# A change to a kernel

A Trainium2 kernel in raw Bass. Each change is traced through the code before it is run; then its result is given, and at the end why.

## The inputs

From the reference program:

~~~python
kernel_name = 'mk_xattn_ffn_d1_seqx_r2_6088c4'
~~~

The reference program's inputs, by name, type and shape:

~~~text
x: float32 [2, 2048, 512]
ctx_1024: float32 [2, 128, 512]
mask_Bx1xSxS2_fk0: float32 [2, 1, 2048, 128]
L0_xattn_wq_w: float32 [512, 512]
L0_xattn_wq_b: float32 [512]
L0_xattn_wk_w: float32 [512, 512]
L0_xattn_wk_b: float32 [512]
L0_xattn_wv_w: float32 [512, 512]
L0_xattn_wv_b: float32 [512]
L0_xattn_wo_w: float32 [512, 512]
L0_xattn_wo_b: float32 [512]
L0_ffn_w_freq_real: float32 [512, 512]
L0_ffn_w_freq_imag: float32 [512, 512]
L0_ffn_bias: float32 [512]
~~~

## The kernel

This version passes the check below.

~~~python
from contextlib import ExitStack
import concourse.bass as bass
from concourse import mybir
ALU = mybir.AluOpType
ACT = mybir.ActivationFunctionType
AX = mybir.AxisListType
F32 = mybir.dt.float32
F32R = mybir.dt.float32r
F16 = mybir.dt.float16
D = 512
NB = 2
S = 2048
KEYS = 128
CH = 256
NC = NB * S // CH
NS = 4 * NC
V0, V1 = -14, NS + 16
NEG = 1e9
MASK_SCALE = 1e-9 / 32.0 ** 0.5 / 8.0
EPS = 1e-5
NX = 6
NM = 3
NZ = 3
NO = 6
SQ = 8.0
SO = 16.0
def plan():
    fills, slots, held = [], {}, []
    early = {
        -10: [("CT", 0), ("CT", 1)],
        -9: [("K", 0)],
        -8: [("K", 1)],
        -4: [("V", 0)], -3: [("V", 1)],
        -2: [("U", 0)], 0: [("U", 1)], 1: [("U", 2)], 2: [("U", 3)], 3: [("M", 0)], 4: [("M", 1)], 5: [("M", 2)], 7: [("M", 3)],
    }
    for v in range(V0, V1):
        c, r = divmod(v, 4)
        mid = {
            0: [("WO", c - 2, 0)],
            1: [("WO", c - 2, 1)],
            2: [("FF", c - 3, 0)],
            3: [("FF", c - 3, 1)],
        }[r]
        mid = [f for f in mid if 0 <= f[1] < NC] + early.get(v, [])
        late = {0: [("Q", c + 1, 1)], 2: [("Q", c + 2, 0)]}.get(r, [])
        late = [f for f in late if 0 <= f[1] < NC]
        base = len(fills)
        fills += mid + late
        mids = list(range(base, base + len(mid)))
        lates = list(range(base + len(mid), len(fills)))
        items = []
        if 0 <= v - 2 < NS:
            items += [("PT", v - 2, 0), ("PT", v - 2, 1)]
        items += [("G", n) for n in mids]
        if 0 <= v + 1 < NS:
            items += [("S", v + 1, 0), ("S", v + 1, 1)]
        if 0 <= v - 3 < NS:
            items += [("PV", v - 3)]
        items += [("G", n) for n in lates]
        slots[v] = (items, held, mids)
        held = lates
    return fills, slots
def stats_slot(c, t):
    return (-12, -9, -5)[c] if c < 3 else 4 * (c - 4) + 3 + t
def norm_slot(c):
    return (-11, -8, -4)[c] if c < 3 else 4 * (c - 3) + 1
def turn_slot(c):
    return norm_slot(c) + 1
def build(nc, x, ctx_in, mask, wq, bq, wk, bk, wv, bv, wo, bo, lparts, tables, bf, eye, out):
    fills, slots = plan()
    at = {f: n for n, f in enumerate(fills)}
    with ExitStack() as stack:
        def sem(name):
            return stack.enter_context(nc.semaphore(name))
        base = 16512
        top = nc.sbuf_usable_end
        stack.enter_context(nc.sbuf_tensor("arena", [128, (top - base) // 4 - 16], F32))
        pos = [base]
        def sb(name, shape, dt, where=None):
            n = 2 if dt == F16 else 4
            for s in shape[1:]:
                n *= s
            n = (n + 31) // 32 * 32
            a = pos[0] if where is None else where
            if where is None:
                pos[0] += n
            assert a + n <= top, (name, a + n, top)
            return nc.alloc_sbuf_tensor_at(name, shape, dt, offset=a), a
        xs, _ = sb("xs", [128, NX, 2, D], F32)
        xn, _ = sb("xn", [128, 2, D], F32)
        xnh, _ = sb("xnh", [128, 2, D], F16)
        xnl, _ = sb("xnl", [128, 2, D], F16)
        xth, _ = sb("xth", [128, 2, 2, 4, 128], F16)
        xtl, _ = sb("xtl", [128, 2, 2, 4, 128], F16)
        wqh, _ = sb("wqh", [128, 4, D], F16)
        wql, _ = sb("wql", [128, 4, D], F16)
        woh, _ = sb("woh", [128, 4, D], F16)
        wol, _ = sb("wol", [128, 4, D], F16)
        mh, _ = sb("mh", [128, 4, D], F16)
        ml, _ = sb("ml", [128, 4, D], F16)
        qh, _ = sb("qh", [128, 2, 4, CH], F16)
        ql, _ = sb("ql", [128, 2, 4, CH], F16)
        qs0, _ = sb("qs0", [128, 4, 4, CH], F16)
        qs1, a_qs1 = sb("qs1", [128, 4, 4, CH], F16)
        qs = [qs0, qs1]
        ks, _ = sb("ks", [128, 4, 4, NB, KEYS], F16)
        vs, _ = sb("vs", [128, NB, D], F32)
        ident, _ = sb("ident", [128, 128], F32)
        ms, _ = sb("ms", [128, NM, 2, KEYS], F32)
        zs, a_zs = sb("zs", [128, NZ, 2, 4, KEYS], F32)
        pt, a_pt = sb("pt", [128, 2, 4, CH], F32)
        rec, _ = sb("rec", [128, 2, CH], F32)
        rzb, _ = sb("rzb", [128, 2, 8, 32], F32)
        cn, _ = sb("cn", [128, 2, CH], F32)
        ch, a_ch = sb("ch", [128, 2, 4, CH], F16)
        cl, _ = sb("cl", [128, 2, 4, CH], F16)
        x1, _ = sb("x1", [128, NO, D], F32)
        x1n, _ = sb("x1n", [128, 2, D], F32)
        x1nh, _ = sb("x1nh", [128, 2, D], F16)
        x1nl, _ = sb("x1nl", [128, 2, D], F16)
        x1h, _ = sb("x1h", [128, 2, 4, 128], F16)
        x1l, _ = sb("x1l", [128, 2, 4, 128], F16)
        assert pos[0] == a_ch + 32768
        tb, _ = sb("tb", [128, 4, D], F32)
        bob, _ = sb("bob", [128, D], F32)
        bfb, _ = sb("bfb", [128, D], F32)
        bqc, _ = sb("bqc", [128, 4], F32)
        bkc, _ = sb("bkc", [128, 4], F32)
        half, _ = sb("half", [128, 2], F32)
        st1, _ = sb("st1", [128, 2, 6], F32)
        ag1, _ = sb("ag1", [128, 2, 2, 2], F32)
        sm1, _ = sb("sm1", [128, 2, 3, 2], F32)
        st2, _ = sb("st2", [128, 2, 6], F32)
        ag2, _ = sb("ag2", [128, 2, 2], F32)
        sm2, _ = sb("sm2", [128, 2, 4], F32)
        nmin, _ = sb("nmin", [128, 4, 8], F32)
        nbias, _ = sb("nbias", [128, 4, 8], F32)
        zsum, _ = sb("zsum", [128, 4, 8], F32)
        rz, _ = sb("rz", [128, 4, 8], F32)
        us, a_us = sb("us", [128, 4, D], F32)
        wvs, a_wv = sb("wvs", [128, 4, D], F32)
        wks, _ = sb("wks", [128, 4, D], F32, a_zs)
        cxs, _ = sb("cxs", [128, NB, D], F32, a_zs + 8192)
        bvb, _ = sb("bvb", [128, D], F32, a_pt + 4096)
        cxt, _ = sb("cxt", [128, NB, 4, KEYS], F32, a_pt)
        kh, _ = sb("kh", [128, 4, NB, KEYS], F16, a_qs1)
        kl, _ = sb("kl", [128, 4, NB, KEYS], F16, a_qs1 + 2048)
        lp, _ = sb("lp", [128, 16, 512], F32, a_ch)
        wqs, _ = sb("wqs", [128, 4, D], F32, a_us)
        wos, _ = sb("wos", [128, 4, D], F32, a_wv)
        bank = [stack.enter_context(nc.psum_tensor(f"bank{i}", [128, 512], F32)) for i in range(8)]
        A, PB, CX, G = bank[0:2], bank[2:4], bank[4], bank[5:8]
        d_x = [sem(f"d_x{i}") for i in range(NX)]
        d_m = [sem(f"d_m{i}") for i in range(NM)]
        d_q = [sem(f"d_q{i}") for i in range(2)]
        d_o = [sem(f"d_o{i}") for i in range(NO)]
        d_eye, d_cx, d_wk, d_wv, d_wo, d_bb = (sem(f"d_{n}") for n in ("eye", "cx", "wk", "wv", "wo", "bb"))
        d_wq = [sem(f"d_wq{i}") for i in range(2)]
        d_b, d_bv, d_tb, d_ks = (sem(f"d_{n}") for n in ("b", "bv", "tb", "ks"))
        d_lp = [sem(f"d_lp{i}") for i in range(4)]
        d_t1 = [sem(f"d_t1{i}") for i in range(2)]
        d_t2 = [sem(f"d_t2{i}") for i in range(2)]
        g_done, sc_done, pt_done, pv_done = (sem(n) for n in ("g_done", "sc_done", "pt_done", "pv_done"))
        g_hi, ex_done, pt_copied, ch_done = (sem(n) for n in ("g_hi", "ex_done", "pt_copied", "ch_done"))
        w_hi, rc_done = sem("w_hi"), sem("rc_done")
        h1_done, h2_done = sem("h1_done"), sem("h2_done")
        g_free, tt_done, eq_done, mn_done = (sem(n) for n in ("g_free", "tt_done", "eq_done", "mn_done"))
        rz_done, cn_done, s1_done, a1_done, s2_done, a2_done, w_lo = (
            sem(n) for n in ("rz_done", "cn_done", "s1_done", "a1_done", "s2_done", "a2_done", "w_lo"))
        l2_done = sem("l2_done")
        p_l1 = sem("p_l1")
        p_const, p_ms, p_nb, p_cl, p_n1, p_xb, p_n2, p_x1b, p_sm, p_l, p_rz = (
            sem(n) for n in ("p_const", "p_ms", "p_nb", "p_cl", "p_n1", "p_xb", "p_n2", "p_x1b", "p_sm", "p_l", "p_rz"))
        hi_count = {}
        for n, f in enumerate(fills):
            if f[0] in ("Q", "M", "K"):
                hi_count[n] = len(hi_count) + 1
        def tile_of(c, t):
            return 2 * c + t
        x_d = x.rearrange("b (c t p) d -> p (b c) t d", t=2, p=128)
        m_d = mask.rearrange("b o (c t p) k -> p (b o c) t k", t=2, p=128)
        o_d = out.rearrange("b (n p) d -> p (b n) d", p=128)
        def w_view(w):
            return w.rearrange("(k p) n -> p k n", p=128)
        block = stack.enter_context(nc.Block())
        @block.sync
        def _(sp):
            def load_x(c):
                if c >= NX:
                    sp.wait_ge(g_free, at["WO", c - NX, 1] + 1)
                sp.dma_start(xs[:, c % NX], x_d[:, c]).then_inc(d_x[c % NX], 16)
            def load_mask(c):
                if c >= NM:
                    sp.wait_ge(tt_done, 2 * (4 * (c - NM) + 3) + 2)
                sp.dma_start(ms[:, c % NM], m_d[:, c]).then_inc(d_m[c % NM], 16)
            def stack_q(c):
                sp.wait_ge(g_free, at["Q", c, 1] + 1)
                if c == 1:
                    sp.wait_ge(d_ks, 12 * 16)
                if c >= 2:
                    sp.wait_ge(sc_done, 2 * (4 * (c - 2) + 3) + 2)
                for j in range(4):
                    for k, src in enumerate((qh, ql, qh)):
                        sp.dma_start(qs[c % 2][32 * k:32 * k + 32, :, j, :],
                                     src[32 * j:32 * j + 32, c % 2, :, :]).then_inc(d_q[c % 2], 16)
            def turn_xn(c):
                sp.wait_ge(h1_done, c + 1)
                sp.wait_ge(p_l1, 2 * c + 2)
                if c >= 2:
                    sp.wait_ge(g_done, at["Q", c - 2, 1] + 1)
                for src, dst in ((xnh, xth), (xnl, xtl)):
                    sp.dma_start_transpose(dst[:, c % 2].rearrange("p t k n -> p (t k) n"),
                                           src[:].rearrange("p t d -> p (t d)")).then_inc(d_t1[c % 2], 16)
            def turn_x1n(c, t):
                n = tile_of(c, t)
                sp.wait_ge(l2_done, n + 1)
                if c >= 1:
                    sp.wait_ge(g_done, at["FF", c - 1, t] + 1)
                for src, dst in ((x1nh, x1h), (x1nl, x1l)):
                    sp.dma_start_transpose(dst[:, t], src[:, t]).then_inc(d_t2[t], 16)
            def store(c, t):
                n = tile_of(c, t)
                sp.wait_ge(g_free, at["FF", c, t] + 1)
                sp.dma_start(o_d[:, n], x1[:, n % NO, :]).then_inc(d_o[n % NO], 16)
            def load_parts(i):
                sp.dma_start(lp[:, 4 * i:4 * i + 4, :], lparts[:, 4 * i:4 * i + 4, :]).then_inc(d_lp[i], 16)
            sp.dma_start(cxs[:], ctx_in.rearrange("b k d -> k b d")).then_inc(d_cx, 16)
            sp.dma_start(ident[:], eye).then_inc(d_eye, 16)
            sp.dma_start(wks[:], w_view(wk)).then_inc(d_wk, 16)
            load_x(0)
            sp.dma_start(bqc[:], bq).then_inc(d_b, 16)
            sp.dma_start(bkc[:], bk).then_inc(d_b, 16)
            for i in range(2):
                sp.dma_start(wqs[:, 2 * i:2 * i + 2], w_view(wq)[:, 2 * i:2 * i + 2]).then_inc(d_wq[i], 16)
            load_x(1)
            sp.dma_start(bvb[:], bv.rearrange("(o n) -> o n", o=1).broadcast_to([128, D])).then_inc(d_bv, 16)
            sp.dma_start(bob[:], bo.rearrange("(o n) -> o n", o=1).broadcast_to([128, D])).then_inc(d_bb, 16)
            sp.dma_start(bfb[:], bf.rearrange("(o n) -> o n", o=1).broadcast_to([128, D])).then_inc(d_bb, 16)
            sp.dma_start(wvs[:], w_view(wv)).then_inc(d_wv, 16)
            load_mask(0)
            load_x(2)
            load_parts(0)
            load_parts(1)
            sp.dma_start(tb[:], tables).then_inc(d_tb, 16)
            load_parts(2)
            turn_xn(0)
            sp.wait_ge(g_free, at["K", 1] + 1)
            for j in range(4):
                for k, src in enumerate((kh, kh, kl)):
                    sp.dma_start(ks[32 * k:32 * k + 32, :, j, :, :].rearrange("p g b k -> p g (b k)"),
                                 src[32 * j:32 * j + 32].rearrange("p g b k -> p g (b k)")).then_inc(d_ks, 16)
            for v in range(V0, V1):
                c, r = divmod(v, 4)
                if r == 3 and 0 <= c - 2 < NC:
                    turn_x1n(c - 2, 0)
                if r == 0 and 0 <= c - 3 < NC:
                    turn_x1n(c - 3, 1)
                if r == 1 and 0 <= c + 1 < NC:
                    stack_q(c + 1)
                for a in range(1, NC):
                    if turn_slot(a) + 1 == v:
                        turn_xn(a)
                if v == 0:
                    sp.wait_ge(g_done, at["V", 1] + 1)
                    sp.dma_start(wos[:], w_view(wo)).then_inc(d_wo, 16)
                if r == 2 and 3 <= c + 4 < NC:
                    load_x(c + 4)
                if v == -2:
                    load_parts(3)
                if r == 0 and 1 <= c + 1 < NC:
                    load_mask(c + 1)
                if r == 3 and 0 <= c - 3 < NC:
                    store(c - 3, 0)
                if r == 0 and 0 <= c - 4 < NC:
                    store(c - 4, 1)
            for i in range(NO):
                sp.wait_ge(d_o[i], 16 * len(range(i, 2 * NC, NO)))
        @block.tensor
        def _(pe):
            def split_mm(o, pairs):
                mm = []
                for (h, l), (m, n) in pairs:
                    mm += [(h, m), (h, n), (l, m)]
                for i, (a, b) in enumerate(mm):
                    last = pe.matmul(o, a, b, start=(i == 0), stop=(i == len(mm) - 1))
                return last
            def full_mm(o, pairs):
                for i, (a, b) in enumerate(pairs):
                    last = pe.matmul(o, a, b, start=(i == 0), stop=(i == len(pairs) - 1))
                return last
            def fill(n):
                kind, c, *rest = fills[n]
                f = rest[0] if rest else 0
                o = G[n % 3]
                if n >= 3:
                    pe.wait_ge(g_free, n - 2)
                if kind == "CT":
                    if c == 0:
                        pe.wait_ge(d_eye, 16)
                        pe.wait_ge(d_cx, 16)
                    for k in range(4):
                        last = pe.transpose(o[:, 128 * k:128 * k + 128], cxs[:, c, 128 * k:128 * k + 128], ident[:])
                elif kind == "K":
                    pe.wait_ge(d_wk, 16)
                    pe.wait_ge(g_free, at["CT", 1] + 1)
                    for i in range(2):
                        g = 2 * c + i
                        last = full_mm(o[:, 256 * i:256 * i + 256],
                                       [(wks[:, k, 128 * g:128 * g + 128], cxt[:, :, k, :]) for k in range(4)])
                elif kind == "V":
                    pe.wait_ge(d_wv, 16)
                    last = full_mm(o[:], [(cxt[:, c, k, :], wvs[:, k, :]) for k in range(4)])
                elif kind == "U":
                    pe.wait_ge(p_l, 6 if c < 2 else 12)
                    pe.wait_ge(d_tb, 16)
                    u, dt = divmod(c, 2)
                    pairs = []
                    for part in range(2):
                        for k in range(2):
                            lhs = lp[:, 4 * (2 * u + part), 256 * k + 128 * dt:256 * k + 128 * dt + 128]
                            pairs.append((lhs, tb[:, 2 * part + k, :]))
                    last = full_mm(o[:], pairs)
                elif kind == "M":
                    pe.wait_ge(g_free, at["U", 3] + 1)
                    last = full_mm(o[:], [(us[:, k, 128 * c:128 * c + 128], tb[:, k, :]) for k in range(4)])
                elif kind == "Q":
                    pe.wait_ge(w_lo, 2)
                    pe.wait_ge(d_t1[c % 2], 32 * (c // 2 + 1))
                    for i in range(2):
                        g = slice(128 * (2 * f + i), 128 * (2 * f + i) + 128)
                        last = split_mm(o[:, 256 * i:256 * i + 256].rearrange("p (t n) -> p t n", t=2),
                                        [((wqh[:, k, g], wql[:, k, g]), (xth[:, c % 2, :, k, :], xtl[:, c % 2, :, k, :]))
                                         for k in range(4)])
                elif kind == "WO":
                    pe.wait_ge(w_lo, 4)
                    pe.wait_ge(ch_done, 4 * c + 4)
                    pe.wait_ge(p_cl, 4 * c + 4)
                    g = slice(128 * f, 128 * f + 128)
                    last = split_mm(o[:], [((ch[:, c % 2, k, g], cl[:, c % 2, k, g]), (woh[:, k, :], wol[:, k, :]))
                                           for k in range(4)])
                elif kind == "FF":
                    pe.wait_ge(g_free, at["M", 3] + 1)
                    pe.wait_ge(d_t2[f], 32 * (c + 1))
                    last = split_mm(o[:], [((x1h[:, f, k, :], x1l[:, f, k, :]), (mh[:, k, :], ml[:, k, :]))
                                           for k in range(4)])
                last.then_inc(g_done, 1)
            def scores(s, t):
                n = 2 * s + t
                c, g = divmod(s, 4)
                if s == 0:
                    pe.wait_ge(d_ks, 12 * 16)
                if g == 0:
                    pe.wait_ge(d_q[c % 2], 12 * 16 * (c // 2 + 1))
                if n >= 2:
                    pe.wait_ge(tt_done, n - 1)
                for j in range(4):
                    last = pe.matmul(A[n % 2][:, 128 * j:128 * j + 128], qs[c % 2][0:96, g, j, 128 * t:128 * t + 128],
                                     ks[0:96, g, j, c // (NC // NB), :], start=True, stop=True)
                last.then_inc(sc_done, 1)
            def turn(s, f):
                n = 2 * s + f
                pe.wait_ge(ex_done, s + 1)
                if n >= 2:
                    pe.wait_ge(pt_copied, n - 1)
                for i in range(2):
                    for t in range(2):
                        a = 256 * i + 128 * t
                        last = pe.transpose(PB[f][:, a:a + 128], zs[:, s % NZ, t, 2 * f + i, :], ident[:])
                last.then_inc(pt_done, 1)
            def weigh(s):
                c, g = divmod(s, 4)
                b = c // (NC // NB)
                pe.wait_ge(pt_copied, 2 * s + 2)
                if s >= 1:
                    pe.wait_ge(cn_done, s)
                else:
                    pe.wait_ge(g_free, at["V", 1] + 1)
                pe.wait_ge(p_rz, s + 1)
                for t in range(2):
                    pe.transpose(CX[:, 256 + 128 * t:384 + 128 * t],
                                 rzb[:, s % 2, 4 * t:4 * t + 4, :], ident[:])
                for j in range(4):
                    h = 32 * (4 * g + j)
                    last = pe.matmul(CX[32 * j:32 * j + 32, 0:256], vs[:, b, h:h + 32],
                                     pt[:, s % 2, j, :], start=True, stop=True)
                last.then_inc(pv_done, 1)
            for v in range(V0, V1):
                for item in slots[v][0]:
                    if item[0] == "S":
                        scores(*item[1:])
                    elif item[0] == "G":
                        fill(item[1])
                    elif item[0] == "PT":
                        turn(*item[1:])
                    else:
                        weigh(item[1])
        @block.scalar
        def _(act):
            def hi(n):
                if n not in hi_count:
                    return
                kind, c, *rest = fills[n]
                f = rest[0] if rest else 0
                src = G[n % 3]
                act.wait_ge(g_done, n + 1)
                if kind == "M":
                    last = act.activation(mh[:, c, :], src[:], ACT.Identity, scale=SO)
                elif kind == "K":
                    if c == 0:
                        act.wait_ge(d_b, 2 * 16)
                    for i in range(2):
                        g = 2 * c + i
                        last = act.activation(kh[:, g], src[:, 256 * i:256 * i + 256].rearrange(
                            "p (b k) -> p b k", b=NB), ACT.Identity, bias=bkc[:, g:g + 1])
                elif kind == "Q":
                    if c == 0:
                        act.wait_ge(p_const, 2)
                    if f == 0 and c >= 2:
                        act.wait_ge(d_q[c % 2], 12 * 16 * (c // 2))
                    for i in range(2):
                        g = 2 * f + i
                        last = act.activation(qh[:, c % 2, g, :], src[:, 256 * i:256 * i + 256], ACT.Identity,
                                              bias=bqc[:, g:g + 1])
                last.then_inc(g_hi, 1)
            def norm_hi1(c):
                act.wait_ge(p_n1, 2 * c + 2)
                if c >= 1:
                    act.wait_ge(d_t1[(c - 1) % 2], 32 * ((c - 1) // 2 + 1))
                act.copy(xnh[:], xn[:]).then_inc(h1_done, 1)
            def norm_hi2(c, t):
                n = tile_of(c, t)
                act.wait_ge(p_n2, n + 1)
                if c >= 1:
                    act.wait_ge(d_t2[t], 32 * c)
                act.copy(x1nh[:, t], x1n[:, t]).then_inc(h2_done, 1)
            def exps(s, t):
                if t == 0:
                    act.wait_ge(p_nb, s + 1)
                for j in range(4):
                    z = zs[:, s % NZ, t, j, :]
                    i = 4 * t + j
                    last = act.activation(z, z, ACT.Exp, bias=nbias[:, s % 4, i:i + 1], scale=-NEG,
                                          accum_out=zsum[:, s % 4, i:i + 1])
                if t == 1:
                    last.then_inc(ex_done, 1)
            def copy_pt(s, f):
                act.wait_ge(pt_done, 2 * s + f + 1)
                if f == 0 and s >= 2:
                    act.wait_ge(pv_done, s - 1)
                act.copy(pt[:, s % 2, 2 * f:2 * f + 2, :], PB[f][:]).then_inc(pt_copied, 1)
            def copy_rec(s):
                act.wait_ge(pv_done, s + 1)
                act.copy(rec[:, s % 2, :], CX[:, 256:512]).then_inc(rc_done, 1)
            def ctx_hi(s):
                c, g = divmod(s, 4)
                act.wait_ge(cn_done, s + 1)
                if g == 0 and c >= 2:
                    act.wait_ge(g_done, at["WO", c - 2, 1] + 1)
                act.copy(ch[:, c % 2, g, :], cn[:, s % 2, :]).then_inc(ch_done, 1)
            for v in range(V0, V1):
                c, r = divmod(v, 4)
                held, mids = slots[v][1:]
                if v == -9:
                    for i in range(2):
                        k = slice(2 * i, 2 * i + 2)
                        act.wait_ge(d_wq[i], 16)
                        act.activation(wqh[:, k], wqs[:, k], ACT.Identity, scale=SQ).then_inc(w_hi, 1)
                if v == 4:
                    act.wait_ge(d_wo, 16)
                    act.activation(woh[:], wos[:], ACT.Identity, scale=SO).then_inc(w_hi, 1)
                if 0 <= v - 4 < NS:
                    copy_rec(v - 4)
                for n in held:
                    hi(n)
                if 0 <= v - 1 < NS:
                    exps(v - 1, 0)
                if 0 <= v - 2 < NS:
                    copy_pt(v - 2, 0)
                    copy_pt(v - 2, 1)
                if 0 <= v - 1 < NS:
                    exps(v - 1, 1)
                if 0 <= v - 4 < NS:
                    ctx_hi(v - 4)
                for n in mids:
                    hi(n)
                if r == 1 and 0 <= c - 2 < NC:
                    norm_hi2(c - 2, 0)
                if r == 2 and 0 <= c - 2 < NC:
                    norm_hi2(c - 2, 1)
                for a in range(NC):
                    if norm_slot(a) == v:
                        norm_hi1(a)
        @block.vector
        def _(dve):
            def lo(n):
                kind, c, *rest = fills[n]
                f = rest[0] if rest else 0
                src = G[n % 3]
                if n in hi_count:
                    dve.wait_ge(g_hi, hi_count[n])
                else:
                    dve.wait_ge(g_done, n + 1)
                if kind == "CT":
                    last = dve.tensor_copy(cxt[:, c], src[:].rearrange("p (k n) -> p k n", k=4))
                elif kind == "V":
                    dve.wait_ge(d_bv, 16)
                    last = dve.tensor_tensor(vs[:, c, :], src[:], bvb[:], ALU.add)
                elif kind == "U":
                    last = dve.tensor_scalar(us[:, c, :], src[:], 1.0 / D, None, ALU.mult)
                elif kind == "M":
                    last = dve.scalar_tensor_tensor(out=ml[:, c, :], in0=src[:], scalar=SO, in1=mh[:, c, :],
                                                    op0=ALU.mult, op1=ALU.subtract)
                elif kind == "K":
                    for i in range(2):
                        g = 2 * c + i
                        last = dve.scalar_tensor_tensor(
                            out=kl[:, g], in0=src[:, 256 * i:256 * i + 256].rearrange("p (b k) -> p b k", b=NB),
                            scalar=bkc[:, g:g + 1], in1=kh[:, g], op0=ALU.add, op1=ALU.subtract)
                elif kind == "Q":
                    for i in range(2):
                        g = 2 * f + i
                        last = dve.scalar_tensor_tensor(
                            out=ql[:, c % 2, g, :], in0=src[:, 256 * i:256 * i + 256], scalar=bqc[:, g:g + 1],
                            in1=qh[:, c % 2, g, :], op0=ALU.add, op1=ALU.subtract)
                elif kind == "WO":
                    n1 = tile_of(c, f)
                    dve.wait_ge(p_xb, n1 + 1)
                    if n1 >= NO:
                        dve.wait_ge(d_o[n1 % NO], 16 * (n1 // NO))
                    last = dve.scalar_tensor_tensor(out=x1[:, n1 % NO, :], in0=src[:], scalar=1.0 / SO,
                                                    in1=xs[:, c % NX, f, :], op0=ALU.mult, op1=ALU.add)
                elif kind == "FF":
                    n1 = tile_of(c, f)
                    dve.wait_ge(p_x1b, n1 + 1)
                    last = dve.scalar_tensor_tensor(out=x1[:, n1 % NO, :], in0=src[:], scalar=1.0 / SO,
                                                    in1=x1[:, n1 % NO, :], op0=ALU.mult, op1=ALU.add)
                last.then_inc(g_free, 1)
            def mask_mul(s, t):
                n = 2 * s + t
                c = s // 4
                dve.wait_ge(sc_done, n + 1)
                dve.wait_ge(p_ms, c + 1)
                if t == 0 and s >= NZ:
                    dve.wait_ge(pt_done, 2 * (s - NZ) + 2)
                dve.tensor_tensor(zs[:, s % NZ, t], A[n % 2][:].rearrange("p (h k) -> p h k", h=4),
                                  ms[:, c % NM, t, :].unsqueeze(1).broadcast_to([128, 4, KEYS]),
                                  ALU.mult).then_inc(tt_done, 1)
            def zero_to_neg(s):
                z = zs[:, s % NZ].rearrange("p t h k -> p (t h k)")
                dve.wait_ge(tt_done, 2 * s + 2)
                dve.scalar_tensor_tensor(out=z, in0=z, scalar=0.0, in1=z, op0=ALU.is_equal,
                                         op1=ALU.subtract).then_inc(eq_done, 1)
            def least(s):
                dve.wait_ge(eq_done, s + 1)
                dve.tensor_reduce(nmin[:, s % 4, :], zs[:, s % NZ].rearrange("p t h k -> p (t h) k"),
                                  AX.X, ALU.min).then_inc(mn_done, 1)
            def recip(s):
                dve.wait_ge(ex_done, s + 1)
                dve.reciprocal(rz[:, s % 4, :], zsum[:, s % 4, :]).then_inc(rz_done, 1)
            def ctx_norm(s):
                dve.wait_ge(rc_done, s + 1)
                if s >= 2:
                    dve.wait_ge(p_cl, s - 1)
                dve.tensor_tensor(cn[:, s % 2, :], CX[:, 0:256], rec[:, s % 2, :], ALU.mult).then_inc(cn_done, 1)
            def norm_lo2(c, t):
                n = tile_of(c, t)
                dve.wait_ge(h2_done, n + 1)
                dve.tensor_tensor(x1nl[:, t], x1n[:, t], x1nh[:, t], ALU.subtract).then_inc(l2_done, 1)
            def stats1(c, t):
                n = tile_of(c, t)
                if t == 0:
                    dve.wait_ge(d_x[c % NX], 16 * (c // NX + 1))
                    if c >= 2:
                        dve.wait_ge(p_n1, 2 * (c - 2) + 2)
                if n >= 2:
                    dve.wait_ge(a1_done, n - 1)
                dve.bn_stats(st1[:, t, :], xs[:, c % NX, t, :]).then_inc(s1_done, 1)
            def mean1(c, t):
                n = tile_of(c, t)
                dve.wait_ge(s1_done, n + 1)
                dve.bn_aggr(ag1[:, c % 2, t, :], st1[:, t, :]).then_inc(a1_done, 1)
            def stats2(c, t):
                n = tile_of(c, t)
                dve.wait_ge(g_free, at["WO", c, t] + 1)
                if n >= 2:
                    dve.wait_ge(p_n2, n - 1)
                dve.bn_stats(st2[:, t, :], x1[:, n % NO, :]).then_inc(s2_done, 1)
            def mean2(c, t):
                n = tile_of(c, t)
                dve.wait_ge(s2_done, n + 1)
                dve.bn_aggr(ag2[:, t, :], st2[:, t, :]).then_inc(a2_done, 1)
            for v in range(V0, V1):
                c, r = divmod(v, 4)
                held, mids = slots[v][1:]
                if v == -9:
                    for i in range(2):
                        k = slice(2 * i, 2 * i + 2)
                        dve.wait_ge(w_hi, i + 1)
                        dve.scalar_tensor_tensor(out=wql[:, k], in0=wqs[:, k], scalar=SQ, in1=wqh[:, k],
                                                 op0=ALU.mult, op1=ALU.subtract).then_inc(w_lo, 1)
                if 0 <= v < NS:
                    mask_mul(v, 0)
                    mask_mul(v, 1)
                for n in held:
                    lo(n)
                if r == 2 and 0 <= c - 2 < NC:
                    norm_lo2(c - 2, 0)
                if r == 3 and 0 <= c - 2 < NC:
                    norm_lo2(c - 2, 1)
                if 0 <= v < NS:
                    zero_to_neg(v)
                if 0 <= v - 4 < NS:
                    ctx_norm(v - 4)
                if 0 <= v < NS:
                    least(v)
                for n in mids:
                    lo(n)
                tasks = []
                tasks += [(stats1, mean1, a, t) for a in range(NC) for t in range(2) if stats_slot(a, t) == v]
                if r == 0 and 0 <= c - 2 < NC:
                    tasks.append((stats2, mean2, c - 2, 0))
                if r == 1 and 0 <= c - 2 < NC:
                    tasks.append((stats2, mean2, c - 2, 1))
                for stats, _, *ct in tasks:
                    stats(*ct)
                if 0 <= v - 2 < NS:
                    recip(v - 2)
                for _, mean, *ct in tasks:
                    mean(*ct)
                if v in (6, 7):
                    k = slice(2 * (v - 6), 2 * (v - 6) + 2)
                    dve.wait_ge(w_hi, 3)
                    dve.scalar_tensor_tensor(out=wol[:, k], in0=wos[:, k], scalar=SO, in1=woh[:, k],
                                             op0=ALU.mult, op1=ALU.subtract).then_inc(w_lo, 1)
        @block.gpsimd
        def _(pool):
            small = [0]
            def step(ins):
                small[0] += 1
                ins.then_inc(p_sm, 1)
                pool.wait_ge(p_sm, small[0])
            def norm1(c):
                pool.wait_ge(a1_done, 2 * c + 2)
                a, m = ag1[:, c % 2], sm1[:, c % 2]
                step(pool.tensor_scalar(m[:, 0, :], a[:, :, 1], EPS, None, ALU.add))
                step(pool.tensor_tensor(m[:, 1, :], m[:, 0, :], half[:], ALU.pow))
                step(pool.tensor_scalar(m[:, 2, :], a[:, :, 0], -1.0, None, ALU.mult))
                if c >= 1:
                    pool.wait_ge(h1_done, c)
                    pool.wait_ge(p_l1, 2 * c)
                for t in range(2):
                    pool.tensor_scalar(xn[:, t, :], xs[:, c % NX, t, :], m[:, 2, t:t + 1], m[:, 1, t:t + 1],
                                       ALU.add, ALU.mult).then_inc(p_n1, 1)
            def norm_lo1(c):
                pool.wait_ge(h1_done, c + 1)
                if c >= 1:
                    pool.wait_ge(d_t1[(c - 1) % 2], 32 * ((c - 1) // 2 + 1))
                for t in range(2):
                    pool.tensor_tensor(xnl[:, t], xn[:, t], xnh[:, t], ALU.subtract).then_inc(p_l1, 1)
            def add_bo(c, t):
                if c == 0 and t == 0:
                    pool.wait_ge(d_bb, 2 * 16)
                pool.wait_ge(p_n1, 2 * c + t + 1)
                z = xs[:, c % NX, t, :]
                pool.tensor_tensor(z, z, bob[:], ALU.add).then_inc(p_xb, 1)
            def norm2(c, t):
                n = tile_of(c, t)
                pool.wait_ge(a2_done, n + 1)
                m = sm2[:, t]
                step(pool.tensor_scalar(m[:, 0:1], ag2[:, t, 1:2], EPS, None, ALU.add))
                step(pool.tensor_tensor(m[:, 1:2], m[:, 0:1], half[:, 0:1], ALU.pow))
                step(pool.tensor_scalar(m[:, 2:3], ag2[:, t, 0:1], -1.0, None, ALU.mult))
                if n >= 2:
                    pool.wait_ge(l2_done, n - 1)
                z = x1[:, n % NO, :]
                pool.tensor_scalar(x1n[:, t, :], z, m[:, 2:3], m[:, 1:2], ALU.add, ALU.mult).then_inc(p_n2, 1)
                pool.wait_ge(p_n2, n + 1)
                pool.tensor_tensor(z, z, bfb[:], ALU.add).then_inc(p_x1b, 1)
            def scale_mask(c):
                pool.wait_ge(d_m[c % NM], 16 * (c // NM + 1))
                z = ms[:, c % NM]
                pool.tensor_scalar(z, z, MASK_SCALE, None, ALU.mult).then_inc(p_ms, 1)
            def bias(s):
                pool.wait_ge(mn_done, s + 1)
                if s >= 4:
                    pool.wait_ge(ex_done, s - 3)
                pool.tensor_scalar(nbias[:, s % 4, :], nmin[:, s % 4, :], NEG, None, ALU.mult).then_inc(p_nb, 1)
            def spread(s):
                pool.wait_ge(rz_done, s + 1)
                if s >= 2:
                    pool.wait_ge(pv_done, s - 1)
                pool.tensor_copy(rzb[:, s % 2], rz[:, s % 4, :].unsqueeze(2).broadcast_to([128, 8, 32])).then_inc(p_rz, 1)
            def ctx_lo(s):
                c, g = divmod(s, 4)
                pool.wait_ge(ch_done, s + 1)
                pool.tensor_tensor(cl[:, c % 2, g, :], cn[:, s % 2, :], ch[:, c % 2, g, :],
                                   ALU.subtract).then_inc(p_cl, 1)
            def fold(q):
                o1, o2 = ((ALU.add, ALU.add), (ALU.subtract, ALU.add),
                          (ALU.add, ALU.subtract), (ALU.subtract, ALU.subtract))[q]
                pool.wait_ge(d_lp[q], 16)
                for i, (a, b, o) in enumerate(((0, 1, o1), (2, 3, o1), (0, 2, o2))):
                    if i == 2:
                        pool.wait_ge(p_l, 3 * q + 2)
                    a, b = 4 * q + a, 4 * q + b
                    pool.tensor_tensor(lp[:, a, :], lp[:, a, :], lp[:, b, :], o).then_inc(p_l, 1)
            pool.memset(half[:], -0.5).then_inc(p_const, 1)
            pool.wait_ge(p_const, 1)
            pool.wait_ge(d_b, 2 * 16)
            pool.tensor_scalar(bqc[:], bqc[:], SQ, None, ALU.mult).then_inc(p_const, 1)
            for v in range(V0, V1):
                c, r = divmod(v, 4)
                if 0 <= v - 3 < NS:
                    spread(v - 3)
                if r == 1 and 0 <= c - 2 < NC:
                    norm2(c - 2, 0)
                if r == 2 and 0 <= c - 2 < NC:
                    norm2(c - 2, 1)
                for a in range(NC):
                    if norm_slot(a) == v:
                        norm1(a)
                if 0 <= v < NS:
                    bias(v)
                if 0 <= v - 4 < NS:
                    ctx_lo(v - 4)
                for a in range(NC):
                    if turn_slot(a) == v:
                        norm_lo1(a)
                if r == 2 and 0 <= c + 1 < NC:
                    scale_mask(c + 1)
                if r == 3 and 0 <= c + 3 < NC:
                    add_bo(c + 3, 0)
                if r == 0 and 0 <= c + 2 < NC:
                    add_bo(c + 2, 1)
                for q in {-6: [0], -5: [1], -3: [2], -2: [3]}.get(v, []):
                    fold(q)
def host_layout(wr, wi):
    import numpy as np
    n = D // 2
    k = np.arange(n)
    p, q = k, (D - k) % D
    z = np.zeros((n, n), wr.dtype)
    def four(m):
        return [m[np.ix_(p, p)].copy(), m[np.ix_(q, p)].copy(), m[np.ix_(p, q)].copy(), m[np.ix_(q, q)].copy()]
    l1 = four(wr)
    a, b, c, d = four(wi)
    a[0], b[0], c[0], d[0] = wr[n, p], z[0], wr[n, q], z[0]
    l2 = [a, b, c, d]
    c, d, a, b = four(wi)
    a[:, 0], b[:, 0], c[:, 0], d[:, 0] = wr[p, n], wr[q, n], z[0], z[0]
    l3 = [a, b, c, d]
    a, b, c, d = four(wr)
    a[0], b[0], c[0], d[0] = wi[n, q], wi[n, p], z[0], z[0]
    a[:, 0], b[:, 0], c[:, 0], d[:, 0] = wi[p, n], wi[q, n], z[0], z[0]
    a[0, 0], b[0, 0] = wr[n, n], z[0, 0]
    l4 = [a, b, c, d]
    parts = np.stack([m.reshape(2, 128, n).transpose(1, 0, 2).reshape(128, 2 * n) for m in l1 + l2 + l3 + l4], 1)
    return np.ascontiguousarray(parts)
def dft_tables():
    import numpy as np
    n = D // 2
    kj = np.outer(np.arange(n), np.arange(D)) % D
    c, s = np.cos(2 * np.pi * kj / D), np.sin(2 * np.pi * kj / D)
    c[0] = 0.5
    s[0] = 1.0 - 2.0 * (np.arange(D) % 2)
    t = np.concatenate([c, s]).astype(np.float32).reshape(4, 128, D).transpose(1, 0, 2)
    return np.ascontiguousarray(t)
def kernel(x, ctx_1024, mask_Bx1xSxS2_fk0, L0_xattn_wq_w, L0_xattn_wq_b, L0_xattn_wk_w, L0_xattn_wk_b,
           L0_xattn_wv_w, L0_xattn_wv_b, L0_xattn_wo_w, L0_xattn_wo_b, L0_ffn_w_freq_real,
           L0_ffn_w_freq_imag, L0_ffn_bias):
    import numpy as np
    import concourse.bacc as bacc
    from concourse.bass_utils import run_bass_kernel_spmd
    nc = bacc.Bacc("TRN2", target_bir_lowering=False, num_devices=1)
    arrays = {
        "in_x": x, "in_ctx": ctx_1024, "in_mask": mask_Bx1xSxS2_fk0,
        "in_wq": L0_xattn_wq_w, "in_bq": L0_xattn_wq_b, "in_wk": L0_xattn_wk_w, "in_bk": L0_xattn_wk_b,
        "in_wv": L0_xattn_wv_w, "in_bv": L0_xattn_wv_b, "in_wo": L0_xattn_wo_w, "in_bo": L0_xattn_wo_b,
        "in_lparts": host_layout(np.asarray(L0_ffn_w_freq_real), np.asarray(L0_ffn_w_freq_imag)),
        "in_tables": dft_tables(), "in_bf": L0_ffn_bias, "in_eye": np.eye(128, dtype=np.float32),
    }
    for n in ("in_bq", "in_bk"):
        arrays[n] = np.asarray(arrays[n]).reshape(4, 128).T
    arrays = {n: np.ascontiguousarray(a) for n, a in arrays.items()}
    args = [nc.dram_tensor(n, a.shape, mybir.dt.from_np(a.dtype), kind="ExternalInput").ap()
            for n, a in arrays.items()]
    args.append(nc.dram_tensor("out_0", (NB, S, D), F32, kind="ExternalOutput").ap())
    build(nc, *args)
    r = run_bass_kernel_spmd(nc, [arrays], core_ids=[0])
    return r.results[0]["out_0"]
~~~

## The check

Each version is built for the chip and then run in the instruction-level simulator with its race detector on. The run must end, and the outputs must be finite and agree with the reference within bounds. A version can fail by a data race, a semaphore race, a deadlock, NaN or inf, wrong values, a read of memory that it has not written, or a refusal by the build. The simulator fills memory that was never written with NaN and refuses most reads of bytes that still belong to an earlier tile. The race detector takes semaphore waits and drains, with what follows from them, as order. Queue order serves between TensorE's matmuls and transposes, except in the row-tile case below; on another engine it does not order a compute instruction's write after an earlier compute instruction's read, whatever the distance. It also counts as data races, when nothing orders them, two engines on one PSUM bank and 32-partition quadrant, reads included; two matmuls from different row tiles of one tiling mode into one bank and quadrant; and two Pool instructions in which different Q7 cores both read or both write the same 16 partitions, the cores being counted from each operand's start partition. A wait on an engine's compute instruction covers its earlier compute instructions. Most reads of SBUF or PSUM bytes last written under another tensor's name are refused, padding included.

## Change 1, to the kernel above

~~~diff
--- before.py
+++ after.py
@@ -14,11 +14,11 @@
 CH = 256
 NC = NB * S // CH
 NS = 4 * NC
-V0, V1 = -14, NS + 16
+V0, V1 = -16, NS + 16
 NEG = 1e9
 MASK_SCALE = 1e-9 / 32.0 ** 0.5 / 8.0
 EPS = 1e-5
-NX = 6
+NX = 7
 NM = 3
 NZ = 3
 NO = 6
@@ -42,8 +42,7 @@
             3: [("FF", c - 3, 1)],
         }[r]
         mid = [f for f in mid if 0 <= f[1] < NC] + early.get(v, [])
-        late = {0: [("Q", c + 1, 1)], 2: [("Q", c + 2, 0)]}.get(r, [])
-        late = [f for f in late if 0 <= f[1] < NC]
+        late = [f for f in [("Q", c + 2, r)] if 0 <= f[1] < NC]
         base = len(fills)
         fills += mid + late
         mids = list(range(base, base + len(mid)))
@@ -61,11 +60,13 @@
         held = lates
     return fills, slots
 def stats_slot(c, t):
-    return (-12, -9, -5)[c] if c < 3 else 4 * (c - 4) + 3 + t
+    return (-15, -8, -5)[c] if c < 3 else 4 * (c - 4) + 1 + t
 def norm_slot(c):
-    return (-11, -8, -4)[c] if c < 3 else 4 * (c - 3) + 1
+    return (-14, -7, -4)[c] if c < 3 else 4 * (c - 4) + 3
+def lo_slot(c, t):
+    return (-13, -6, -3)[c] if c < 3 else 4 * (c - 3) + t
 def turn_slot(c):
-    return norm_slot(c) + 1
+    return (-12, -5, -2)[c] if c < 3 else 4 * (c - 3) + 2
 def build(nc, x, ctx_in, mask, wq, bq, wk, bk, wv, bv, wo, bo, lparts, tables, bf, eye, out):
     fills, slots = plan()
     at = {f: n for n, f in enumerate(fills)}
@@ -194,7 +195,7 @@
                     sp.wait_ge(tt_done, 2 * (4 * (c - NM) + 3) + 2)
                 sp.dma_start(ms[:, c % NM], m_d[:, c]).then_inc(d_m[c % NM], 16)
             def stack_q(c):
-                sp.wait_ge(g_free, at["Q", c, 1] + 1)
+                sp.wait_ge(g_free, at["Q", c, 3] + 1)
                 if c == 1:
                     sp.wait_ge(d_ks, 12 * 16)
                 if c >= 2:
@@ -207,7 +208,7 @@
                 sp.wait_ge(h1_done, c + 1)
                 sp.wait_ge(p_l1, 2 * c + 2)
                 if c >= 2:
-                    sp.wait_ge(g_done, at["Q", c - 2, 1] + 1)
+                    sp.wait_ge(g_done, at["Q", c - 2, 3] + 1)
                 for src, dst in ((xnh, xth), (xnl, xtl)):
                     sp.dma_start_transpose(dst[:, c % 2].rearrange("p t k n -> p (t k) n"),
                                            src[:].rearrange("p t d -> p (t d)")).then_inc(d_t1[c % 2], 16)
@@ -251,28 +252,28 @@
                                  src[32 * j:32 * j + 32].rearrange("p g b k -> p g (b k)")).then_inc(d_ks, 16)
             for v in range(V0, V1):
                 c, r = divmod(v, 4)
-                if r == 3 and 0 <= c - 2 < NC:
-                    turn_x1n(c - 2, 0)
                 if r == 0 and 0 <= c - 3 < NC:
                     turn_x1n(c - 3, 1)
+                if r == 0 and 1 <= c + 1 < NC:
+                    load_mask(c + 1)
+                if r == 0 and 0 <= c - 4 < NC:
+                    store(c - 4, 1)
                 if r == 1 and 0 <= c + 1 < NC:
                     stack_q(c + 1)
                 for a in range(1, NC):
-                    if turn_slot(a) + 1 == v:
+                    if turn_slot(a) == v:
                         turn_xn(a)
                 if v == 0:
                     sp.wait_ge(g_done, at["V", 1] + 1)
                     sp.dma_start(wos[:], w_view(wo)).then_inc(d_wo, 16)
-                if r == 2 and 3 <= c + 4 < NC:
-                    load_x(c + 4)
-                if v == -2:
+                if v == -3:
                     load_parts(3)
-                if r == 0 and 1 <= c + 1 < NC:
-                    load_mask(c + 1)
+                if r == 3 and 0 <= c - 2 < NC:
+                    turn_x1n(c - 2, 0)
+                if r == 3 and 3 <= c + 5 < NC:
+                    load_x(c + 5)
                 if r == 3 and 0 <= c - 3 < NC:
                     store(c - 3, 0)
-                if r == 0 and 0 <= c - 4 < NC:
-                    store(c - 4, 1)
             for i in range(NO):
                 sp.wait_ge(d_o[i], 16 * len(range(i, 2 * NC, NO)))
         @block.tensor
@@ -326,11 +327,10 @@
                 elif kind == "Q":
                     pe.wait_ge(w_lo, 2)
                     pe.wait_ge(d_t1[c % 2], 32 * (c // 2 + 1))
-                    for i in range(2):
-                        g = slice(128 * (2 * f + i), 128 * (2 * f + i) + 128)
-                        last = split_mm(o[:, 256 * i:256 * i + 256].rearrange("p (t n) -> p t n", t=2),
-                                        [((wqh[:, k, g], wql[:, k, g]), (xth[:, c % 2, :, k, :], xtl[:, c % 2, :, k, :]))
-                                         for k in range(4)])
+                    g = slice(128 * f, 128 * f + 128)
+                    last = split_mm(o[:, 0:256].rearrange("p (t n) -> p t n", t=2),
+                                    [((wqh[:, k, g], wql[:, k, g]), (xth[:, c % 2, :, k, :], xtl[:, c % 2, :, k, :]))
+                                     for k in range(4)])
                 elif kind == "WO":
                     pe.wait_ge(w_lo, 4)
                     pe.wait_ge(ch_done, 4 * c + 4)
@@ -417,10 +417,7 @@
                         act.wait_ge(p_const, 2)
                     if f == 0 and c >= 2:
                         act.wait_ge(d_q[c % 2], 12 * 16 * (c // 2))
-                    for i in range(2):
-                        g = 2 * f + i
-                        last = act.activation(qh[:, c % 2, g, :], src[:, 256 * i:256 * i + 256], ACT.Identity,
-                                              bias=bqc[:, g:g + 1])
+                    last = act.activation(qh[:, c % 2, f, :], src[:, 0:256], ACT.Identity, bias=bqc[:, f:f + 1])
                 last.then_inc(g_hi, 1)
             def norm_hi1(c):
                 act.wait_ge(p_n1, 2 * c + 2)
@@ -470,8 +467,6 @@
                     act.activation(woh[:], wos[:], ACT.Identity, scale=SO).then_inc(w_hi, 1)
                 if 0 <= v - 4 < NS:
                     copy_rec(v - 4)
-                for n in held:
-                    hi(n)
                 if 0 <= v - 1 < NS:
                     exps(v - 1, 0)
                 if 0 <= v - 2 < NS:
@@ -481,7 +476,7 @@
                     exps(v - 1, 1)
                 if 0 <= v - 4 < NS:
                     ctx_hi(v - 4)
-                for n in mids:
+                for n in held + mids:
                     hi(n)
                 if r == 1 and 0 <= c - 2 < NC:
                     norm_hi2(c - 2, 0)
@@ -517,11 +512,9 @@
                             out=kl[:, g], in0=src[:, 256 * i:256 * i + 256].rearrange("p (b k) -> p b k", b=NB),
                             scalar=bkc[:, g:g + 1], in1=kh[:, g], op0=ALU.add, op1=ALU.subtract)
                 elif kind == "Q":
-                    for i in range(2):
-                        g = 2 * f + i
-                        last = dve.scalar_tensor_tensor(
-                            out=ql[:, c % 2, g, :], in0=src[:, 256 * i:256 * i + 256], scalar=bqc[:, g:g + 1],
-                            in1=qh[:, c % 2, g, :], op0=ALU.add, op1=ALU.subtract)
+                    last = dve.scalar_tensor_tensor(
+                        out=ql[:, c % 2, f, :], in0=src[:, 0:256], scalar=bqc[:, f:f + 1],
+                        in1=qh[:, c % 2, f, :], op0=ALU.add, op1=ALU.subtract)
                 elif kind == "WO":
                     n1 = tile_of(c, f)
                     dve.wait_ge(p_xb, n1 + 1)
@@ -601,19 +594,17 @@
                 if 0 <= v < NS:
                     mask_mul(v, 0)
                     mask_mul(v, 1)
-                for n in held:
-                    lo(n)
-                if r == 2 and 0 <= c - 2 < NC:
-                    norm_lo2(c - 2, 0)
-                if r == 3 and 0 <= c - 2 < NC:
-                    norm_lo2(c - 2, 1)
                 if 0 <= v < NS:
                     zero_to_neg(v)
                 if 0 <= v - 4 < NS:
                     ctx_norm(v - 4)
                 if 0 <= v < NS:
                     least(v)
-                for n in mids:
+                if r == 2 and 0 <= c - 2 < NC:
+                    norm_lo2(c - 2, 0)
+                if r == 3 and 0 <= c - 2 < NC:
+                    norm_lo2(c - 2, 1)
+                for n in held + mids:
                     lo(n)
                 tasks = []
                 tasks += [(stats1, mean1, a, t) for a in range(NC) for t in range(2) if stats_slot(a, t) == v]
@@ -651,12 +642,11 @@
                 for t in range(2):
                     pool.tensor_scalar(xn[:, t, :], xs[:, c % NX, t, :], m[:, 2, t:t + 1], m[:, 1, t:t + 1],
                                        ALU.add, ALU.mult).then_inc(p_n1, 1)
-            def norm_lo1(c):
+            def norm_lo1(c, t):
                 pool.wait_ge(h1_done, c + 1)
-                if c >= 1:
+                if c >= 1 and t == 0:
                     pool.wait_ge(d_t1[(c - 1) % 2], 32 * ((c - 1) // 2 + 1))
-                for t in range(2):
-                    pool.tensor_tensor(xnl[:, t], xn[:, t], xnh[:, t], ALU.subtract).then_inc(p_l1, 1)
+                pool.tensor_tensor(xnl[:, t], xn[:, t], xnh[:, t], ALU.subtract).then_inc(p_l1, 1)
             def add_bo(c, t):
                 if c == 0 and t == 0:
                     pool.wait_ge(d_bb, 2 * 16)
@@ -719,19 +709,20 @@
                 for a in range(NC):
                     if norm_slot(a) == v:
                         norm1(a)
+                if r == 0 and 0 <= c + 3 < NC:
+                    add_bo(c + 3, 0)
+                if 0 <= v - 4 < NS:
+                    ctx_lo(v - 4)
                 if 0 <= v < NS:
                     bias(v)
-                if 0 <= v - 4 < NS:
-                    ctx_lo(v - 4)
                 for a in range(NC):
-                    if turn_slot(a) == v:
-                        norm_lo1(a)
-                if r == 2 and 0 <= c + 1 < NC:
+                    for t in range(2):
+                        if lo_slot(a, t) == v:
+                            norm_lo1(a, t)
+                if r == 0 and 0 <= c + 1 < NC:
                     scale_mask(c + 1)
-                if r == 3 and 0 <= c + 3 < NC:
-                    add_bo(c + 3, 0)
-                if r == 0 and 0 <= c + 2 < NC:
-                    add_bo(c + 2, 1)
+                if r == 2 and 0 <= c + 3 < NC:
+                    add_bo(c + 3, 1)
                 for q in {-6: [0], -5: [1], -3: [2], -2: [3]}.get(v, []):
                     fold(q)
 def host_layout(wr, wi):
~~~

### Trace

1. The diff, in order.
   - `V0` goes from -14 to -16. `NX` goes from 6 to 7, touching `xs`, `d_x` and every `c % NX`.
   - `plan()`: one late fill `("Q", c + 2, r)` per slot, four quarter fills per chunk, on banks `G`.
   - `stats_slot`, `norm_slot` and `turn_slot` get new tables; `lo_slot(c, t)` is new.
   - `stack_q` and `turn_xn` wait on `at["Q", ., 3]`.
   - The SP loop is reordered: `load_x(c + 5)` at r == 3, `load_parts(3)` at -3, `turn_xn` at `turn_slot`.
   - PE, ACT and DVE `Q` bodies use one 256-column half of a bank.
   - ACT `hi` and DVE `lo` take `held + mids` together, later in the slot. `norm_lo2` moves.
   - Pool: `norm_lo1(c, t)` is split. `add_bo(c + 3, 0)` moves to r == 0, `add_bo(c + 3, 1)` to r == 2, `scale_mask` to r == 0, and `ctx_lo` goes before `bias`.

2. Space. `xs` grows by 2*512*4 = 4096 bytes.
   - The buffers from `xs` (28672) to `cn` end at 136704 past base. The block from `ch` to `x1l` is 32768, giving 169472. `tb`, `bob` and `bfb` add 12288, the small ones 896, `us` and `wvs` 16384. The total is 199040.
   - With `base = 16512` the end is 215552.
   - The Trainium skill gives 224 KiB = 229376 per partition, less 16 KiB of scratch. A base of 16384 + 128 puts that scratch below the base, so about 13,800 bytes should remain.
   - If the scratch were at the top instead, 215552 would exceed 212992. The base value speaks against that reading. The assertion `pos[0] == a_ch + 32768` still holds, because only `xs` grew.

3. Fill order: CT0, CT1 = 0, 1 (slot -10); K0 = 2 (-9); K1 = 3, Q00 = 4 (-8); Q01 = 5; Q02 = 6; Q03 = 7 (-5); V0 = 8, Q10 = 9 (-4).
   - Can PE's `pe.wait_ge(g_free, n - 2)` block for good? A late fill at v needs the fill three back, at latest a mid of v-1, freed by DVE in slot v-1. A mid at v needs the late fill of v-2, freed as `held` in slot v-1.
   - The DVE and ACT work ahead of those frees includes `ctx_norm(v-5)`, `exps(v-2)` and `copy_pt(v-3)`. It needs PE items up to the `PT` items of slot v-1, which precede slot v. The ring is sound.
   - `held` indices are below `mids` indices, so `hi_count` stays in order.

4. Quarter `Q` operands. `o[:, 0:256]` as (t n) holds 2*128 columns, and stationary `wqh[:, k, g]` has 128 columns. `qh[:, c % 2, f, :]` has 256. All four f values are written before `stack_q` passes `at["Q", c, 3] + 1`. For c >= 2 the f == 0 `hi` waits `d_q`, and the later f values follow it. Legal and ordered.

5. Transposition chain for `xn`, middle trip a = 4: stats at 1 and 2, norm 3, lo 4 and 5, turn 6, Q(4,0) at 8.
   - `norm1(5)` at slot 7 waits `p_l1 >= 10`, given by `norm_lo1(4, 1)` at slot 5.
   - `norm_lo1(c, 1)` has no `d_t1` wait of its own, but t == 0 waited earlier in the same stream.
   - `turn_xn(4)` waits `g_done` for Q(2,3), a late fill of slot 3. Closed.

6. Loading `xs`: chunk k loads at 4(k-5)+3, so k = 3 at -5 and k = 7 at 11. The k = 7 load waits for WO(0,1), a mid of slot 9, and stats for k = 7 come at 13. For k = 3, stats are at -3, after SP's slot -5. The value `16 * (c // NX + 1)` on `d_x[c % NX]` matches. Closed, provided the engines get that far.

7. Pool prologue, by hand. The relevant lines in each slot are `norm1(a)` at `norm_slot(a)`, then `if r == 0 and 0 <= c + 3 < NC: add_bo(c + 3, 0)`, and later `if r == 2 ...: add_bo(c + 3, 1)`.
   - v = -14: `norm1(0)` raises `p_n1` to 2, fed by DVE stats at -15.
   - v = -13: `norm_lo1(0, 0)` and `norm_lo1(0, 1)`.
   - v = -12: c = -3, r = 0, `add_bo(0, 0)` waits `p_n1 >= 1`. Met.
   - v = -10: c = -3, r = 2, `add_bo(0, 1)` waits `p_n1 >= 2`. Met.
   - v = -8: c = -2, r = 0, `add_bo(1, 0)` runs `pool.wait_ge(p_n1, 2 * c + t + 1)`, which is `p_n1 >= 3`.

8. Who can raise `p_n1` to 3? The only increments are `ALU.add, ALU.mult).then_inc(p_n1, 1)` inside `norm1`, on Pool itself. `norm_slot(1)` is -7, one slot after -8. Pool therefore waits at -8 for an instruction that it issues only at -7, with the semaphore standing at 2.
   - Is the slot arithmetic right? divmod(-8, 4) = (-2, 0), and -2 + 3 = 1, inside 0..15. Yes.
   - In the old code `add_bo(1, 0)` sat at r == 3, c = -2, v = -5, after `norm1(1)` at -8, so the wait was met.
   - The other chunks are fine: `add_bo(2, 0)` at -4 follows `norm1(2)` in the same slot, and k >= 3 has norm at 4(k-4)+3, before 4(k-3). Only k = 1 is inverted.

9. What runs before the stall, and could it fail otherwise?
   - DVE reaches -8 and aggregates chunk 1. ACT stops in `norm_hi1(1)` at `p_n1 >= 4`, after its slot -7 fills.
   - PE does CT, K and the first Q fills. These write separate `G` banks under `g_free`, and readers wait `g_done` or `g_hi`. ACT's `hi` and DVE's `lo` on one bank are separated by `g_hi`.
   - `add_bo(0, t)` rewrites `xs` chunk 0 after `p_n1`, which follows the DVE statistics through `a1_done`.
   - `xth` and `xtl` for chunk 0 come through `d_t1[0] >= 32`, and `ks` through `g_free`. No unordered pair or unwritten read shows in this stretch.
   - SP then sticks in `turn_xn(1)` on `h1_done >= 2`, so nothing outside Pool releases it.

10. Remaining places, briefly. `scale_mask(c + 1)` at r == 0 needs `load_mask(c + 1)`, issued by SP in the same slot ahead of `store`; there is no cycle. `ctx_lo(v-4)` before `bias(v)` needs `ctx_hi(v-4)`, whose chain uses `bias(v-1)` only. `stack_q(c+1)` at r == 1 waits for a `lo` done in DVE slot v-1. These steady-state moves are consistent.

11. Weighing. Step 8 is a self-wait on one in-order engine, independent of timing, met in the prologue before any score is computed. The space question in step 2 is unlikely to bite. The forecast is a hang: Pool at `p_n1 >= 3`, with ACT, SP and then the others stopping behind it.

Verdict before the run: it deadlocks (chance of passing: 2 in 100).

### Result

The version deadlocked.

~~~text
DeadlockException: Deadlock detected!
simulate(): machine quiescent with 11 timeline(s) still parked — deadlock:
  Core 0: PL waits for an instruction of its own.
  Core 0: PL is stuck at I-8041 (TensorTensor, kernel.py:655): p_n1 (Sem167) is 2 and must be >= 3. PL I-8051 (TensorScalarPtr, kernel.py:643) would add 1, but comes 5 instructions after this wait, on the same engine; 29 more instructions would add to it.
  Core 0: DVE is stuck at I-6266 (TensorScalarPtr, kernel.py:515): g_hi (Sem142) is 3 and must be >= 4. ACT I-4780 (Activation, kernel.py:420) would add 1, but comes 3 instructions after I-4776, where ACT is stuck; 66 more instructions would add to it.
  Core 0: PE is stuck at I-788 (EventSemaphore, just before kernel.py:290): g_free (Sem150) is 5 and must be >= 6. DVE I-6266 (TensorScalarPtr, kernel.py:515) would add 1, but DVE is stuck at it; 136 more instructions would add to it.
  Core 0: SP is stuck at I-149 (EventSemaphore, just before kernel.py:213): h1_done (Sem148) is 1 and must be >= 2. ACT I-4777 (TensorCopy, kernel.py:426) would a
~~~

## Trying a fix

Step 8 found it: PL's wait at I-8041, p_n1 at 2 and needing 3, is add_bo(1, 0) in slot -8; I-8051, five later, is norm1(1) in slot -7. Setting norm_slot(1) to -8 puts norm1 first and keeps the new add_bo schedule.

~~~diff
--- before.py
+++ after.py
@@ -63,5 +63,5 @@
     return (-15, -8, -5)[c] if c < 3 else 4 * (c - 4) + 1 + t
 def norm_slot(c):
-    return (-14, -7, -4)[c] if c < 3 else 4 * (c - 4) + 3
+    return (-14, -8, -4)[c] if c < 3 else 4 * (c - 4) + 3
 def lo_slot(c, t):
     return (-13, -6, -3)[c] if c < 3 else 4 * (c - 3) + t
~~~

Pool now issues norm1(1) before add_bo(1, 0). DVE runs stats and mean for chunk 1 in slot -8 after K1's lo, and ACT converts K1 before norm_hi1(1), so no circle forms; turn_xn(0) precedes SP's wait for K1. Chunks 2 and 3 already have norm first. No buffer or count changes. The remaining risk is a steady-state race or deadlock that the early stop hid. Chance of passing: 88 in 100.

The patched version passed the check.

The run confirms that `norm1(1)` in slot -8 meets `add_bo(1, 0)` in time, and the check finds no second fault; the patched version was not run on a chip. The patch cures the fault, with no wait dropped or added. It gives up the distance of one slot between chunk 1's statistics at -8 and its `norm1`: Pool now waits for them in the same slot through `a1_done`. Delaying `add_bo(1, 0)` until after `norm1(1)` should also end this self-wait.

## Why change 1 failed

The deciding rule, from the code and the message, is that an engine cannot pass a wait that only its own later instruction meets. The Trainium skill calls GpSimdE's queue strict FIFO and lists unsatisfiable semaphore waits as a cause of hangs, so a chip would hang too (not run). Before the change the slots protected this wait: `norm1(1)` at -8, `add_bo(1, 0)` at -5.

The trace in hindsight. The forecast of a hang was right, and steps 7 and 8 decided it.

The stopping places that step 9 gives for ACT and SP agree with the message. DVE goes on past the slot -8 that step 9 names: it stops in slot -6, at the `lo` of Q01. `g_hi` 3 is K0, K1 and Q00. `g_free` 5 is CT0, CT1, K0, K1 and Q00.

Step 2's reading of where the scratch lies was a guess. This version was built and simulated with `NX = 7`, and the patched version keeps it and passes, so the space doubt is settled. The patched version also leaves the fill ring, the quarter `Q` fills and the moved `scale_mask` of steps 3, 4 and 10 as they were.

To carry over. When a software-pipelined schedule is shifted and its prologue slots come from a table while another call uses a modular rule such as `c + 3` at r == 0, list both slots for each prologue chunk. Check that every same-engine wait comes after the instruction that meets it.
